# A change to a kernel

A Trainium2 kernel in Tile. Each change is traced through the code before it is run; then its result is given, and at the end why.

## The reference

~~~python
import numpy as np
import jax
import jax.numpy as jnp
def _softmax(x, axis=-1):
    return jax.nn.softmax(x, axis=axis)
def _gelu(x):
    return jax.nn.gelu(x, approximate=True)
def _silu(x):
    return jax.nn.silu(x)
def _sigmoid(x):
    return jax.nn.sigmoid(x)
def _layernorm(x, axis=-1, eps=1e-05):
    m = jnp.mean(x, axis=axis, keepdims=True)
    v = jnp.var(x, axis=axis, keepdims=True)
    return (x - m) / jnp.sqrt(v + eps)
def _scatter_add(tgt, idx, src, axis=0):
    return tgt.at[idx].add(src)
def _segment_sum(src, seg, n):
    return jax.ops.segment_sum(src, seg, n)
kernel_name = 'mk_sandwich_d1_jaxref_r4_d23767'
def setup_inputs(seed: int=0):
    np.random.seed(seed)
    _w = jnp.asarray
    def _L0_attn_setup():
        import jax, jax.numpy as jnp
        import numpy as np
        def log_g(x):
            return jnp.where(x >= 0, jnp.log(jax.nn.relu(x) + 0.5), -jax.nn.softplus(-x))
        key = jax.random.key(seed)
        k1, k2, k3 = jax.random.split(key, 3)
        B, S, D = (4, 1024, 512)
        D_INNER = int(D * 1.5)
        x = jax.random.normal(k1, (B, S, D), dtype=jnp.float32)
        w_hg = jax.random.normal(k2, (D, 2 * D_INNER), dtype=jnp.float32) * D ** (-0.5)
        w_out = jax.random.normal(k3, (D_INNER, D), dtype=jnp.float32) * D_INNER ** (-0.5)
        return {'x': x, 'w_hg': w_hg, 'w_out': w_out}
    _L0_attn_in = _L0_attn_setup()
    def _L0_ffn_setup():
        import jax, jax.numpy as jnp
        import numpy as np
        NUM_EXPERTS = 8
        TOP_K = 2
        EMB = 512
        MLP = 1024
        B, S = (4, 256)
        key = jax.random.key(seed)
        ks = jax.random.split(key, 5)
        scale_x = 1.0
        return {'x': jax.random.normal(ks[0], (B, S, EMB), dtype=jnp.float32), 'gate_kernel': jax.random.normal(ks[1], (EMB, NUM_EXPERTS), dtype=jnp.float32) / np.sqrt(EMB), 'w0_kernel': jax.random.normal(ks[2], (NUM_EXPERTS, EMB, MLP), dtype=jnp.float32) / np.sqrt(EMB), 'w1_kernel': jax.random.normal(ks[3], (NUM_EXPERTS, EMB, MLP), dtype=jnp.float32) / np.sqrt(EMB), 'wo_kernel': jax.random.normal(ks[4], (NUM_EXPERTS, MLP, EMB), dtype=jnp.float32) / np.sqrt(MLP)}
    _L0_ffn_in = _L0_ffn_setup()
    _d = {'L0_attn_x': _L0_attn_in['x'], 'L0_attn_w_hg': _L0_attn_in['w_hg'], 'L0_attn_w_out': _L0_attn_in['w_out'], 'L0_ffn_gate_kernel': _L0_ffn_in['gate_kernel'], 'L0_ffn_w0_kernel': _L0_ffn_in['w0_kernel'], 'L0_ffn_w1_kernel': _L0_ffn_in['w1_kernel'], 'L0_ffn_wo_kernel': _L0_ffn_in['wo_kernel']}
    _x0 = _d['L0_attn_x']
    _d['L0_attn_x'] = jax.random.normal(jax.random.fold_in(jax.random.key(seed), 1), (2, 1024, 512), dtype=_x0.dtype)
    del _x0
    return _d
def reference(L0_attn_x, L0_attn_w_hg, L0_attn_w_out, L0_ffn_gate_kernel, L0_ffn_w0_kernel, L0_ffn_w1_kernel, L0_ffn_wo_kernel):
    def _L0_attn_ref(x, w_hg, w_out):
        import jax, jax.numpy as jnp
        import numpy as np
        def log_g(x):
            return jnp.where(x >= 0, jnp.log(jax.nn.relu(x) + 0.5), -jax.nn.softplus(-x))
        hg = jnp.einsum('bsd,de->bse', x, w_hg)
        hidden, gate = jnp.split(hg, 2, axis=-1)
        log_coeffs = -jax.nn.softplus(gate)
        log_z = -jax.nn.softplus(-gate)
        log_values = log_z + log_g(hidden)
        a_star = jnp.cumsum(log_coeffs, axis=1)
        log_h = a_star + jax.lax.cumlogsumexp(log_values - a_star, axis=1)
        h = jnp.exp(log_h)
        out = jnp.einsum('bse,ed->bsd', h, w_out)
        return out
    def _L0_ffn_ref(x, gate_kernel, w0_kernel, w1_kernel, wo_kernel):
        import jax, jax.numpy as jnp
        import numpy as np
        NUM_EXPERTS = 8
        TOP_K = 2
        EMB = 512
        MLP = 1024
        B, S = (4, 256)
        gate_logits = jnp.einsum('bsd,de->bse', x, gate_kernel)
        top_k_weights, top_k_indices = jax.lax.top_k(gate_logits, TOP_K)
        top_k_weights = jax.nn.softmax(top_k_weights.astype(jnp.float32), axis=-1).astype(x.dtype)
        one_hot = jax.nn.one_hot(top_k_indices, NUM_EXPERTS, dtype=x.dtype)
        combine = jnp.einsum('bsk,bske->bse', top_k_weights, one_hot)
        h0 = jnp.einsum('bsd,edm->bsem', x, w0_kernel)
        h1 = jnp.einsum('bsd,edm->bsem', x, w1_kernel)
        inter = jax.nn.silu(h0) * h1
        out = jnp.einsum('bse,bsem,emd->bsd', combine, inter, wo_kernel)
        return out
    x = L0_attn_x
    x = x + _layernorm(_L0_attn_ref(_layernorm(x, axis=-1), L0_attn_w_hg, L0_attn_w_out), axis=-1)
    x = x + _layernorm(_L0_ffn_ref(_layernorm(x, axis=-1), L0_ffn_gate_kernel, L0_ffn_w0_kernel, L0_ffn_w1_kernel, L0_ffn_wo_kernel), axis=-1)
    return x
_drawn_inputs = setup_inputs
def setup_inputs(seed=0):
    import zlib
    import numpy as np
    out = dict(_drawn_inputs(seed))
    spreads = {}
    factors = {}
    for name, (base, spread) in spreads.items():
        noise = np.random.default_rng([zlib.crc32(name.encode()), seed]).standard_normal(out[name].shape)
        drawn = base * np.exp(spread * noise) if base else spread * noise
        out[name] = jnp.asarray(drawn.astype(out[name].dtype))
    for name, factor in factors.items():
        out[name] = (out[name] * factor).astype(out[name].dtype)
    return out
~~~

## The kernel

This version passes the check below.

~~~python
from contextlib import ExitStack
import concourse.bass as bass
import concourse.tile as tile
from concourse import mybir
from concourse.bass import ts
from concourse.masks import make_identity
from concourse._compat import with_exitstack
F32 = mybir.dt.float32
I32 = mybir.dt.int32
U32 = mybir.dt.uint32
AF = mybir.ActivationFunctionType
ALU = mybir.AluOpType
P = 128
EPS = 1e-5
@with_exitstack
def kernel_body(
    ctx: ExitStack,
    tc: tile.TileContext,
    x: bass.AP,
    w_hg: bass.AP,
    w_out: bass.AP,
    w_gate: bass.AP,
    w0: bass.AP,
    w1: bass.AP,
    wo: bass.AP,
    out: bass.AP,
):
    nc = tc.nc
    B, S, D = x.shape
    DI = w_out.shape[0]
    E = w_gate.shape[1]
    M = w0.shape[2]
    T = B * S
    CH = 512
    NB = T // CH
    BPS = S // CH
    NT = CH // P
    KD = D // P
    KE = DI // P
    KM = M // P
    G = 2
    NG = KM // G
    EG = 2
    NEG = KE // EG
    xf = x.rearrange("b s d -> (b s) d").rearrange("(n t p) d -> n p t d", p=P, t=NT)
    of = out.rearrange("b s d -> (b s) d").rearrange("(n t p) d -> n p t d", p=P, t=NT)
    const = ctx.enter_context(tc.tile_pool(name="const", bufs=1))
    wpool = ctx.enter_context(tc.tile_pool(name="wpool", bufs=NG))
    small = ctx.enter_context(tc.tile_pool(name="small", bufs=3))
    psum = ctx.enter_context(tc.tile_pool(name="psum", bufs=2, space=bass.MemoryType.PSUM))
    ident = const.tile([P, P], F32, tag="ident", name="ident")
    make_identity(nc, ident)
    eps = const.tile([P, 1], F32, tag="eps", name="eps")
    nc.gpsimd.memset(eps, EPS)
    iota_i = const.tile([P, E], I32, tag="iota_i", name="iota_i")
    nc.gpsimd.iota(iota_i, pattern=[[1, E]], base=0, channel_multiplier=0)
    iota = const.tile([P, E], F32, tag="iota", name="iota")
    nc.vector.tensor_copy(iota, iota_i)
    x_sb = [const.tile([P, NT, D], F32, tag=f"x{n}", name=f"x{n}") for n in range(NB)]
    yT = [const.tile([P, KD, CH], F32, tag=f"yT{n}", name=f"yT{n}") for n in range(NB)]
    comb = [const.tile([P, NT, E], F32, tag=f"comb{n}", name=f"comb{n}") for n in range(NB)]
    wg_sb = const.tile([P, KD, E], F32, tag="wg", name="wg_sb")
    def load_expert(e: int):
        t0, t1, t2 = [], [], []
        for g in range(NG):
            a = wpool.tile([P, KD, G * P], F32, tag="w0", name=f"w0_{e}_{g}")
            b = wpool.tile([P, KD, G * P], F32, tag="w1", name=f"w1_{e}_{g}")
            nc.sync.dma_start(a, w0[e, :, ts(g, G * P)].rearrange("(k p) m -> p k m", p=P))
            nc.sync.dma_start(b, w1[e, :, ts(g, G * P)].rearrange("(k p) m -> p k m", p=P))
            t0.append(a)
            t1.append(b)
        for g in range(NG):
            c = wpool.tile([P, G, D], F32, tag="wo", name=f"wo_{e}_{g}")
            nc.sync.dma_start(c, wo[e, ts(g, G * P), :].rearrange("(k p) d -> p k d", p=P))
            t2.append(c)
        return t0, t1, t2
    def ln_stats(tiles, name: str):
        mv = small.tile([P, NT, 2], F32, tag="mv", name=f"mv_{name}")
        for t, src in enumerate(tiles):
            st = small.tile([P, 6], F32, tag="bnst", name=f"bnst_{name}_{t}")
            nc.vector.bn_stats(st, src)
            nc.vector.bn_aggr(mv[:, t, :], st)
        rstd = small.tile([P, NT], F32, tag="rstd", name=f"rstd_{name}")
        nc.scalar.activation(rstd, mv[:, :, 1], AF.Sqrt, bias=eps)
        nc.vector.reciprocal(rstd, rstd)
        return mv, rstd
    with tc.tile_pool(name="win", bufs=1) as win, tc.tile_pool(name="wk", bufs=2) as wk:
        whg_sb = [win.tile([P, 2, KD, EG * P], F32, tag=f"whg{g}", name=f"whg{g}") for g in range(NEG)]
        wout_sb = win.tile([P, KE, D], F32, tag="wout", name="wout_sb")
        nc.sync.dma_start(x_sb[0], xf[0])
        for g in range(NEG):
            for half in range(2):
                (nc.sync, nc.scalar)[half].dma_start(
                    whg_sb[g][:, half],
                    w_hg[:, half * DI + g * EG * P : half * DI + (g + 1) * EG * P].rearrange(
                        "(k p) e -> p k e", p=P
                    ),
                )
        for n in range(1, NB):
            nc.sync.dma_start(x_sb[n], xf[n])
        nc.sync.dma_start(wout_sb, w_out.rearrange("(k p) d -> p k d", p=P))
        nc.sync.dma_start(wg_sb, w_gate.rearrange("(k p) e -> p k e", p=P))
        expert = load_expert(0)
        def normed_transposed(n: int, mv, rstd, dst, what: str):
            for t in range(NT):
                xn = wk.tile([P, D], F32, tag="xn", name=f"xn_{what}_{n}_{t}")
                nc.vector.tensor_scalar(
                    xn, x_sb[n][:, t, :], mv[:, t, 0:1], rstd[:, t : t + 1], ALU.subtract, ALU.mult
                )
                pt = psum.tile([P, KD, P], F32, tag="tp", name=f"pt_{what}_{n}_{t}")
                for k in range(KD):
                    nc.tensor.transpose(pt[:, k, :], xn[:, ts(k, P)], ident)
                nc.vector.tensor_copy(dst[:, :, ts(t, P)], pt)
        h_sb = {}
        def scan_block(n: int):
            mv, rstd = ln_stats([x_sb[n][:, t, :] for t in range(NT)], f"in_{n}")
            xT = wk.tile([P, KD, CH], F32, tag="xT", name=f"xT_{n}")
            normed_transposed(n, mv, rstd, xT, "in")
            h = wk.tile([P, KE, CH], F32, tag="h", name=f"h_{n}")
            h_sb[n] = h
            for ec in range(KE):
                ph = psum.tile([P, CH], F32, tag="pa", name=f"ph_{n}_{ec}")
                pg = psum.tile([P, CH], F32, tag="pb", name=f"pg_{n}_{ec}")
                for half, pp in ((1, pg), (0, ph)):
                    for k in range(KD):
                        nc.tensor.matmul(
                            pp,
                            whg_sb[ec // EG][:, half, k, ts(ec % EG, P)],
                            xT[:, k, :],
                            start=(k == 0),
                            stop=(k == KD - 1),
                        )
                z = wk.tile([P, CH], F32, tag="z", name=f"z_{n}_{ec}")
                c = wk.tile([P, CH], F32, tag="c", name=f"c_{n}_{ec}")
                s = wk.tile([P, CH], F32, tag="s", name=f"s_{n}_{ec}")
                nc.scalar.activation(z, pg, AF.Sigmoid)
                nc.scalar.activation(c, pg, AF.Sigmoid, scale=-1.0)
                nc.scalar.activation(s, ph, AF.Sigmoid)
                nc.vector.scalar_tensor_tensor(s, ph, 0.5, s, ALU.add, ALU.max)
                nc.vector.tensor_mul(z, z, s)
                first = n % BPS == 0
                nc.vector.tensor_tensor_scan(
                    h[:, ec, :],
                    c,
                    z,
                    0.0 if first else h_sb[n - 1][:, ec, CH - 1 : CH],
                    ALU.mult,
                    ALU.add,
                )
        def out_block(n: int):
            h = h_sb[n]
            for t in range(NT):
                po = psum.tile([P, D], F32, tag="po", name=f"pgru_{n}_{t}")
                for ec in range(KE):
                    nc.tensor.matmul(
                        po, h[:, ec, ts(t, P)], wout_sb[:, ec, :], start=(ec == 0), stop=(ec == KE - 1)
                    )
                st = small.tile([P, 6], F32, tag="bnst", name=f"bnst_gru_{n}_{t}")
                mv = small.tile([P, 2], F32, tag="mv1", name=f"mv_gru_{n}_{t}")
                rstd = small.tile([P, 1], F32, tag="rstd1", name=f"rstd_gru_{n}_{t}")
                nc.vector.bn_stats(st, po)
                nc.vector.bn_aggr(mv, st)
                nc.scalar.activation(rstd, mv[:, 1:2], AF.Sqrt, bias=eps)
                nc.vector.reciprocal(rstd, rstd)
                xn = wk.tile([P, D], F32, tag="xn", name=f"xn_gru_{n}_{t}")
                nc.vector.tensor_scalar(xn, po, mv[:, 0:1], rstd, ALU.subtract, ALU.mult)
                nc.vector.tensor_add(x_sb[n][:, t, :], x_sb[n][:, t, :], xn)
            mv, rstd = ln_stats([x_sb[n][:, t, :] for t in range(NT)], f"mid_{n}")
            normed_transposed(n, mv, rstd, yT[n], "mid")
            lg = small.tile([P, NT, E], F32, tag="lg", name=f"lg_{n}")
            mx = small.tile([P, NT, 8], F32, tag="mx", name=f"mx_{n}")
            ix = small.tile([P, NT, 8], U32, tag="ix", name=f"ix_{n}")
            for t in range(NT):
                pl = psum.tile([P, E], F32, tag="tp", name=f"pl_{n}_{t}")
                for k in range(KD):
                    nc.tensor.matmul(
                        pl, yT[n][:, k, ts(t, P)], wg_sb[:, k, :], start=(k == 0), stop=(k == KD - 1)
                    )
                nc.vector.tensor_copy(lg[:, t, :], pl)
                nc.vector.max(mx[:, t, :], lg[:, t, :])
                nc.vector.max_index(ix[:, t, :], mx[:, t, :], lg[:, t, :])
            fx = small.tile([P, NT, 2], F32, tag="fx", name=f"fx_{n}")
            nc.vector.tensor_copy(fx, ix[:, :, 0:2])
            df = small.tile([P, NT], F32, tag="df", name=f"df_{n}")
            nc.vector.tensor_sub(df, mx[:, :, 0], mx[:, :, 1])
            tw = small.tile([P, 2, NT], F32, tag="tw", name=f"tw_{n}")
            nc.scalar.activation(tw[:, 0, :], df, AF.Sigmoid)
            nc.scalar.activation(tw[:, 1, :], df, AF.Sigmoid, scale=-1.0)
            for t in range(NT):
                o2 = small.tile([P, E], F32, tag="o2", name=f"o2_{n}_{t}")
                nc.vector.tensor_scalar(
                    comb[n][:, t, :], iota, fx[:, t, 0:1], tw[:, 0, t : t + 1], ALU.is_equal, ALU.mult
                )
                nc.vector.tensor_scalar(o2, iota, fx[:, t, 1:2], tw[:, 1, t : t + 1], ALU.is_equal, ALU.mult)
                nc.vector.tensor_add(comb[n][:, t, :], comb[n][:, t, :], o2)
        scan_block(0)
        for n in range(1, NB):
            scan_block(n)
            out_block(n - 1)
        out_block(NB - 1)
    with tc.tile_pool(name="accp", bufs=1) as accp, tc.tile_pool(name="fk", bufs=2) as fk:
        acc = [accp.tile([P, NT, D], F32, tag=f"acc{n}", name=f"acc{n}") for n in range(NB)]
        def finish(n: int):
            mv, rstd = ln_stats([acc[n][:, t, :] for t in range(NT)], f"out_{n}")
            for t in range(NT):
                a = acc[n][:, t, :]
                nc.vector.tensor_scalar(a, a, mv[:, t, 0:1], rstd[:, t : t + 1], ALU.subtract, ALU.mult)
                nc.vector.tensor_add(a, a, x_sb[n][:, t, :])
                nc.sync.dma_start(of[n][:, t, :], a)
        for e in range(E):
            t0, t1, t2 = expert if e == 0 else load_expert(e)
            for n in range(NB):
                inter = []
                for m in range(KM):
                    p0 = psum.tile([P, CH], F32, tag="pa", name=f"p0_{e}_{n}_{m}")
                    p1 = psum.tile([P, CH], F32, tag="pb", name=f"p1_{e}_{n}_{m}")
                    for pp, w in ((p0, t0), (p1, t1)):
                        for k in range(KD):
                            nc.tensor.matmul(
                                pp,
                                w[m // G][:, k, ts(m % G, P)],
                                yT[n][:, k, :],
                                start=(k == 0),
                                stop=(k == KD - 1),
                            )
                    si = fk.tile([P, CH], F32, tag="si", name=f"si_{e}_{n}_{m}")
                    nc.scalar.activation(si, p0, AF.Silu)
                    it = fk.tile([P, CH], F32, tag="it", name=f"it_{e}_{n}_{m}", bufs=KM + 2)
                    nc.vector.tensor_mul(it, si, p1)
                    inter.append(it)
                for t in range(NT):
                    po = psum.tile([P, D], F32, tag="po", name=f"po_{e}_{n}_{t}")
                    for m in range(KM):
                        nc.tensor.matmul(
                            po,
                            inter[m][:, ts(t, P)],
                            t2[m // G][:, m % G, :],
                            start=(m == 0),
                            stop=(m == KM - 1),
                        )
                    a = acc[n][:, t, :]
                    cw = comb[n][:, t, e : e + 1]
                    if e == 0:
                        nc.vector.tensor_scalar(a, po, cw, None, ALU.mult)
                    else:
                        nc.vector.scalar_tensor_tensor(a, po, cw, a, ALU.mult, ALU.add)
                if e == E - 1:
                    finish(n)
_INS = [
    "L0_attn_x",
    "L0_attn_w_hg",
    "L0_attn_w_out",
    "L0_ffn_gate_kernel",
    "L0_ffn_w0_kernel",
    "L0_ffn_w1_kernel",
    "L0_ffn_wo_kernel",
]
_OUTS = [((2, 1024, 512), "float32")]
def kernel(**inputs):
    import numpy as _np
    import concourse.bacc as _bacc
    import concourse.tile as _tile
    from concourse import mybir as _mybir
    from concourse.bass_utils import run_bass_kernel_spmd as _run
    nc = _bacc.Bacc("TRN2", target_bir_lowering=False, num_devices=1)
    arrays, args = {}, []
    for name in _INS:
        a = _np.ascontiguousarray(inputs[name])
        arrays[f"in_{name}_dram"] = a
        args.append(nc.dram_tensor(f"in_{name}_dram", a.shape, _mybir.dt.from_np(a.dtype), kind="ExternalInput").ap())
    for i, (shape, dtype) in enumerate(_OUTS):
        dt = _mybir.dt.from_np(_np.dtype(dtype))
        args.append(nc.dram_tensor(f"out_{i}_dram", shape, dt, kind="ExternalOutput").ap())
    with _tile.TileContext(nc) as tc:
        kernel_body(tc, *args)
    r = _run(nc, [arrays], core_ids=[0])
    got = tuple(r.results[0][f"out_{i}_dram"] for i in range(len(_OUTS)))
    return got[0]
~~~

## The check

Each version is built for the chip and then run in the instruction-level simulator with its race detector on. The run must end, and the outputs must be finite and agree with the reference within bounds. A version can fail by a data race, a semaphore race, a deadlock, NaN or inf, wrong values, a read of memory that it has not written, or a refusal by the build. The simulator fills memory that was never written with NaN and refuses most reads of bytes that still belong to an earlier tile. Tile gives a tile its slot at its first write; tiles of one tag take their slots in the order in which the code first writes them, while other ready work may be reordered; a deadlock over slots is found when the kernel is built. The race detector takes semaphore waits and drains, with what follows from them, as order. Queue order serves between TensorE's matmuls and transposes, except in the row-tile case below; on another engine it does not order a compute instruction's write after an earlier compute instruction's read, whatever the distance. It also counts as data races, when nothing orders them, two engines on one PSUM bank and 32-partition quadrant, reads included; two matmuls from different row tiles of one tiling mode into one bank and quadrant; and two Pool instructions in which different Q7 cores both read or both write the same 16 partitions, the cores being counted from each operand's start partition. A wait on an engine's compute instruction covers its earlier compute instructions. Most reads of SBUF or PSUM bytes last written under another tensor's name are refused, padding included.

## Change 1, to the kernel above

~~~diff
--- before.py
+++ after.py
@@ -10,6 +10,8 @@
 U32 = mybir.dt.uint32
 AF = mybir.ActivationFunctionType
 ALU = mybir.AluOpType
+AX = mybir.AxisListType
+ET = mybir.EngineType
 P = 128
 EPS = 1e-5
 @with_exitstack
@@ -35,45 +37,70 @@
     NB = T // CH
     BPS = S // CH
     NT = CH // P
+    TT = T // P
     KD = D // P
     KE = DI // P
     KM = M // P
-    G = 2
-    NG = KM // G
     EG = 2
     NEG = KE // EG
+    HM = 512
+    NH = M // HM
+    KH = HM // P
+    NI = (2 * T + E * (P - 1)) // P
     xf = x.rearrange("b s d -> (b s) d").rearrange("(n t p) d -> n p t d", p=P, t=NT)
     of = out.rearrange("b s d -> (b s) d").rearrange("(n t p) d -> n p t d", p=P, t=NT)
+    xs = nc.dram_tensor("xs_scratch", (E * T, D), F32, kind="Internal").ap()
+    ys = nc.dram_tensor("ys_scratch", (NI * P, D), F32, kind="Internal").ap()
     const = ctx.enter_context(tc.tile_pool(name="const", bufs=1))
-    wpool = ctx.enter_context(tc.tile_pool(name="wpool", bufs=NG))
     small = ctx.enter_context(tc.tile_pool(name="small", bufs=3))
     psum = ctx.enter_context(tc.tile_pool(name="psum", bufs=2, space=bass.MemoryType.PSUM))
     ident = const.tile([P, P], F32, tag="ident", name="ident")
     make_identity(nc, ident)
+    ones = const.tile([P, P], F32, tag="ones", name="ones")
+    nc.gpsimd.memset(ones, 1.0)
+    before = const.tile([P, P], F32, tag="before", name="before")
+    nc.gpsimd.affine_select(
+        before, ones, pattern=[[1, P]], compare_op=ALU.is_gt, fill=0.0, base=0, channel_multiplier=-1
+    )
     eps = const.tile([P, 1], F32, tag="eps", name="eps")
     nc.gpsimd.memset(eps, EPS)
-    iota_i = const.tile([P, E], I32, tag="iota_i", name="iota_i")
-    nc.gpsimd.iota(iota_i, pattern=[[1, E]], base=0, channel_multiplier=0)
-    iota = const.tile([P, E], F32, tag="iota", name="iota")
-    nc.vector.tensor_copy(iota, iota_i)
+    def iota_f(shape, pattern, name: str):
+        i = const.tile(shape, I32, tag=f"{name}_i", name=f"{name}_i")
+        nc.gpsimd.iota(i, pattern=pattern, base=0, channel_multiplier=0)
+        f = const.tile(shape, F32, tag=name, name=name)
+        nc.vector.tensor_copy(f, i)
+        return f
+    iota = iota_f([P, NT, E], [[0, NT], [1, E]], "iota")
+    first_row = iota_f([P, NT, E], [[0, NT], [T, E]], "first_row")
+    thresholds = iota_f([P, E, TT], [[0, E], [P, TT]], "thresholds")
+    item_no = iota_f([P, NI, E], [[1, NI], [0, E]], "item_no")
     x_sb = [const.tile([P, NT, D], F32, tag=f"x{n}", name=f"x{n}") for n in range(NB)]
-    yT = [const.tile([P, KD, CH], F32, tag=f"yT{n}", name=f"yT{n}") for n in range(NB)]
-    comb = [const.tile([P, NT, E], F32, tag=f"comb{n}", name=f"comb{n}") for n in range(NB)]
     wg_sb = const.tile([P, KD, E], F32, tag="wg", name="wg_sb")
-    def load_expert(e: int):
-        t0, t1, t2 = [], [], []
-        for g in range(NG):
-            a = wpool.tile([P, KD, G * P], F32, tag="w0", name=f"w0_{e}_{g}")
-            b = wpool.tile([P, KD, G * P], F32, tag="w1", name=f"w1_{e}_{g}")
-            nc.sync.dma_start(a, w0[e, :, ts(g, G * P)].rearrange("(k p) m -> p k m", p=P))
-            nc.sync.dma_start(b, w1[e, :, ts(g, G * P)].rearrange("(k p) m -> p k m", p=P))
-            t0.append(a)
-            t1.append(b)
-        for g in range(NG):
-            c = wpool.tile([P, G, D], F32, tag="wo", name=f"wo_{e}_{g}")
-            nc.sync.dma_start(c, wo[e, ts(g, G * P), :].rearrange("(k p) d -> p k d", p=P))
-            t2.append(c)
-        return t0, t1, t2
+    hot = [const.tile([P, TT, E], F32, tag=f"hot{c}", name=f"hot{c}") for c in range(2)]
+    tw = const.tile([P, 2, TT], F32, tag="tw", name="tw")
+    row = const.tile([P, 2, TT], F32, tag="row", name="row")
+    row_i = const.tile([P, 2, TT], I32, tag="row_i", name="row_i")
+    zeros = const.tile([P, D], F32, tag="zeros", name="zeros")
+    nc.gpsimd.memset(zeros, 0.0)
+    for e in range(E):
+        nc.gpsimd.dma_start(xs[e * T : e * T + P, :], zeros)
+    taken = const.tile([P, E], F32, tag="taken", name="taken")
+    nc.gpsimd.memset(taken, 0.0)
+    def weight_tiles(pool, i: int):
+        a = [pool.tile([P, KD, HM], F32, tag=f"w0_{i}_{g}", name=f"w0_{i}_{g}") for g in range(NH)]
+        b = [pool.tile([P, KD, HM], F32, tag=f"w1_{i}_{g}", name=f"w1_{i}_{g}") for g in range(NH)]
+        c = [pool.tile([P, KH, D], F32, tag=f"wo_{i}_{g}", name=f"wo_{i}_{g}") for g in range(NH)]
+        return a, b, c
+    def load_weights(tiles, e):
+        a, b, c = tiles
+        for g in range(NH):
+            for t, w in ((a[g], w0), (b[g], w1)):
+                nc.sync.dma_start(
+                    t, w[e, :, ts(g, HM)].rearrange("o (k p) m -> p (o k) m", p=P)
+                )
+        for g in range(NH):
+            nc.sync.dma_start(c[g], wo[e, ts(g, HM), :].rearrange("o (k p) d -> p (o k) d", p=P))
+    weights = [weight_tiles(const, 0), None]
     def ln_stats(tiles, name: str):
         mv = small.tile([P, NT, 2], F32, tag="mv", name=f"mv_{name}")
         for t, src in enumerate(tiles):
@@ -100,10 +127,11 @@
             nc.sync.dma_start(x_sb[n], xf[n])
         nc.sync.dma_start(wout_sb, w_out.rearrange("(k p) d -> p k d", p=P))
         nc.sync.dma_start(wg_sb, w_gate.rearrange("(k p) e -> p k e", p=P))
-        expert = load_expert(0)
+        load_weights(weights[0], slice(0, 1))
         def normed_transposed(n: int, mv, rstd, dst, what: str):
-            for t in range(NT):
-                xn = wk.tile([P, D], F32, tag="xn", name=f"xn_{what}_{n}_{t}")
+            kept = []
+            for t in range(NT):
+                xn = wk.tile([P, D], F32, tag=f"xn_{what}", name=f"xn_{what}_{n}_{t}", bufs=(2, NT)[what == "mid"])
                 nc.vector.tensor_scalar(
                     xn, x_sb[n][:, t, :], mv[:, t, 0:1], rstd[:, t : t + 1], ALU.subtract, ALU.mult
                 )
@@ -111,10 +139,12 @@
                 for k in range(KD):
                     nc.tensor.transpose(pt[:, k, :], xn[:, ts(k, P)], ident)
                 nc.vector.tensor_copy(dst[:, :, ts(t, P)], pt)
+                kept.append(xn)
+            return kept
         h_sb = {}
         def scan_block(n: int):
             mv, rstd = ln_stats([x_sb[n][:, t, :] for t in range(NT)], f"in_{n}")
-            xT = wk.tile([P, KD, CH], F32, tag="xT", name=f"xT_{n}")
+            xT = wk.tile([P, KD, CH], F32, tag="xT", name=f"xT_{n}", bufs=1)
             normed_transposed(n, mv, rstd, xT, "in")
             h = wk.tile([P, KE, CH], F32, tag="h", name=f"h_{n}")
             h_sb[n] = h
@@ -162,11 +192,12 @@
                 nc.vector.bn_aggr(mv, st)
                 nc.scalar.activation(rstd, mv[:, 1:2], AF.Sqrt, bias=eps)
                 nc.vector.reciprocal(rstd, rstd)
-                xn = wk.tile([P, D], F32, tag="xn", name=f"xn_gru_{n}_{t}")
+                xn = wk.tile([P, D], F32, tag="xn_gru", name=f"xn_gru_{n}_{t}")
                 nc.vector.tensor_scalar(xn, po, mv[:, 0:1], rstd, ALU.subtract, ALU.mult)
                 nc.vector.tensor_add(x_sb[n][:, t, :], x_sb[n][:, t, :], xn)
             mv, rstd = ln_stats([x_sb[n][:, t, :] for t in range(NT)], f"mid_{n}")
-            normed_transposed(n, mv, rstd, yT[n], "mid")
+            yT = wk.tile([P, KD, CH], F32, tag="yT", name=f"yT_{n}", bufs=1)
+            y = normed_transposed(n, mv, rstd, yT, "mid")
             lg = small.tile([P, NT, E], F32, tag="lg", name=f"lg_{n}")
             mx = small.tile([P, NT, 8], F32, tag="mx", name=f"mx_{n}")
             ix = small.tile([P, NT, 8], U32, tag="ix", name=f"ix_{n}")
@@ -174,7 +205,7 @@
                 pl = psum.tile([P, E], F32, tag="tp", name=f"pl_{n}_{t}")
                 for k in range(KD):
                     nc.tensor.matmul(
-                        pl, yT[n][:, k, ts(t, P)], wg_sb[:, k, :], start=(k == 0), stop=(k == KD - 1)
+                        pl, yT[:, k, ts(t, P)], wg_sb[:, k, :], start=(k == 0), stop=(k == KD - 1)
                     )
                 nc.vector.tensor_copy(lg[:, t, :], pl)
                 nc.vector.max(mx[:, t, :], lg[:, t, :])
@@ -183,69 +214,184 @@
             nc.vector.tensor_copy(fx, ix[:, :, 0:2])
             df = small.tile([P, NT], F32, tag="df", name=f"df_{n}")
             nc.vector.tensor_sub(df, mx[:, :, 0], mx[:, :, 1])
-            tw = small.tile([P, 2, NT], F32, tag="tw", name=f"tw_{n}")
-            nc.scalar.activation(tw[:, 0, :], df, AF.Sigmoid)
-            nc.scalar.activation(tw[:, 1, :], df, AF.Sigmoid, scale=-1.0)
-            for t in range(NT):
-                o2 = small.tile([P, E], F32, tag="o2", name=f"o2_{n}_{t}")
-                nc.vector.tensor_scalar(
-                    comb[n][:, t, :], iota, fx[:, t, 0:1], tw[:, 0, t : t + 1], ALU.is_equal, ALU.mult
-                )
-                nc.vector.tensor_scalar(o2, iota, fx[:, t, 1:2], tw[:, 1, t : t + 1], ALU.is_equal, ALU.mult)
-                nc.vector.tensor_add(comb[n][:, t, :], comb[n][:, t, :], o2)
+            mine = slice(n * NT, (n + 1) * NT)
+            nc.scalar.activation(tw[:, 0, mine], df, AF.Sigmoid)
+            nc.scalar.activation(tw[:, 1, mine], df, AF.Sigmoid, scale=-1.0)
+            for c in range(2):
+                nc.vector.tensor_tensor(
+                    hot[c][:, mine, :], iota, fx[:, :, c : c + 1].to_broadcast([P, NT, E]), ALU.is_equal
+                )
+            both = small.tile([P, NT, E], F32, tag="both", name=f"both_{n}")
+            nc.vector.tensor_add(both, hot[0][:, mine, :], hot[1][:, mine, :])
+            pr = psum.tile([P, NT, E], F32, tag="tp", name=f"pr_{n}")
+            for t in range(NT):
+                sofar = small.tile([P, E], F32, tag="sofar", name=f"sofar_{n}_{t}", bufs=NT + 1)
+                nc.vector.tensor_copy(sofar, taken)
+                nc.tensor.matmul(pr[:, t, :], before, both[:, t, :], start=True, stop=False)
+                nc.tensor.matmul(pr[:, t, :], ones, sofar, start=False, stop=True)
+                nc.vector.tensor_add(taken, taken, both[:, t, :])
+            rank = small.tile([P, NT, E], F32, tag="rank", name=f"rank_{n}")
+            nc.vector.tensor_add(rank, pr, first_row)
+            for c in range(2):
+                pick = small.tile([P, NT, E], F32, tag="pick", name=f"pick_{n}_{c}")
+                nc.vector.tensor_mul(pick, rank, hot[c][:, mine, :])
+                nc.vector.tensor_reduce(row[:, c, mine], pick, AX.X, ALU.add)
+            nc.vector.tensor_copy(row_i[:, :, mine], row[:, :, mine])
+            for t in range(NT):
+                for c in range(2):
+                    nc.gpsimd.indirect_dma_start(
+                        xs,
+                        bass.IndirectOffsetOnAxis(ap=row_i[:, c, n * NT + t : n * NT + t + 1], axis=0),
+                        y[t],
+                        None,
+                    )
         scan_block(0)
         for n in range(1, NB):
             scan_block(n)
             out_block(n - 1)
         out_block(NB - 1)
-    with tc.tile_pool(name="accp", bufs=1) as accp, tc.tile_pool(name="fk", bufs=2) as fk:
-        acc = [accp.tile([P, NT, D], F32, tag=f"acc{n}", name=f"acc{n}") for n in range(NB)]
-        def finish(n: int):
-            mv, rstd = ln_stats([acc[n][:, t, :] for t in range(NT)], f"out_{n}")
-            for t in range(NT):
-                a = acc[n][:, t, :]
+        pc = psum.tile([P, E], F32, tag="tp", name="pc")
+        nc.tensor.matmul(pc, ones, taken, start=True, stop=True)
+        full = small.tile([P, E, TT], F32, tag="full", name="full", bufs=1)
+        nc.vector.tensor_tensor(full, pc.unsqueeze(2).to_broadcast([P, E, TT]), thresholds, ALU.is_gt)
+        count = small.tile([P, E], F32, tag="count", name="count", bufs=1)
+        nc.vector.tensor_reduce(count, full, AX.X, ALU.add)
+        nc.vector.tensor_scalar(count[:, 0:1], count[:, 0:1], 1.0, None, ALU.max)
+        end = small.tile([P, E], F32, tag="end", name="end", bufs=1)
+        nc.vector.tensor_tensor_scan(end, ones[:, 0:E], count, 0.0, ALU.mult, ALU.add)
+        by = const.tile([P, 4, E], F32, tag="by", name="by")
+        shift, last, cut, late = (by[:, i, :] for i in range(4))
+        nc.vector.tensor_sub(shift, end, count)
+        nc.vector.scalar_tensor_tensor(shift, shift, float(P), first_row[:, 0, :], ALU.mult, ALU.subtract)
+        nc.vector.tensor_scalar(last, pc, -float(P), 0.0, ALU.add, ALU.max)
+        nc.vector.tensor_scalar(cut, count, -1.0, float(P), ALU.add, ALU.mult)
+        nc.vector.tensor_sub(late, cut, last)
+        nc.vector.tensor_scalar(late, late, 0.0, None, ALU.max)
+        nc.vector.tensor_add(last, last, first_row[:, 0, :])
+        nc.vector.tensor_add(cut, cut, first_row[:, 0, :])
+        step = small.tile([P, 2, E], F32, tag="step", name="step", bufs=1)
+        nc.vector.tensor_copy(step, by[:, 0:2, :])
+        nc.vector.tensor_sub(step[:, :, 0 : E - 1], by[:, 0:2, 0 : E - 1], by[:, 0:2, 1:E])
+        later = small.tile([P, NI, E], F32, tag="later", name="later", bufs=1)
+        nc.vector.tensor_tensor(later, end.unsqueeze(1).to_broadcast([P, NI, E]), item_no, ALU.is_gt)
+        table = small.tile([P, 2, NI], F32, tag="table", name="table", bufs=1)
+        nc.vector.tensor_reduce(table[:, 0, :], later, AX.X, ALU.add)
+        nc.vector.tensor_scalar(table[:, 0, :], table[:, 0, :], -1.0, float(E), ALU.mult, ALU.add)
+        nc.vector.tensor_scalar(table[:, 0, :], table[:, 0, :], float(E - 1), None, ALU.min)
+        table_i = const.tile([P, 2, NI], I32, tag="table_i", name="table_i")
+        nc.vector.tensor_copy(table_i[:, 0, :], table[:, 0, :])
+        for i in range(2):
+            part = small.tile([P, NI, E], F32, tag="part", name=f"part{i}")
+            nc.vector.tensor_mul(part, later, step[:, i : i + 1, :].to_broadcast([P, NI, E]))
+            nc.vector.tensor_reduce(table[:, i, :], part, AX.X, ALU.add)
+        nc.vector.scalar_tensor_tensor(
+            table[:, 0, :], item_no[:, :, 0], float(P), table[:, 0, :], ALU.mult, ALU.subtract
+        )
+        nc.vector.tensor_tensor(table[:, 0, :], table[:, 0, :], table[:, 1, :], ALU.min)
+        nc.vector.tensor_copy(table_i[:, 1, :], table[:, 0, :])
+    where_i = const.tile([P, 2, TT], I32, tag="where_i", name="where_i")
+    for c in range(2):
+        def of_expert(what, name: str):
+            pick = small.tile([P, TT, E], F32, tag="pick2", name=f"pick2_{name}_{c}")
+            nc.vector.tensor_mul(pick, hot[c], what.unsqueeze(1).to_broadcast([P, TT, E]))
+            r = small.tile([P, TT], F32, tag=name, name=f"{name}_{c}")
+            nc.vector.tensor_reduce(r, pick, AX.X, ALU.add)
+            return r
+        is_late = of_expert(cut, "cut")
+        nc.vector.tensor_tensor(is_late, row[:, c, :], is_late, ALU.is_ge)
+        nc.vector.tensor_mul(is_late, is_late, of_expert(late, "late"))
+        at = of_expert(shift, "shift")
+        nc.vector.tensor_add(at, at, row[:, c, :])
+        nc.vector.tensor_add(at, at, is_late)
+        nc.vector.tensor_copy(where_i[:, c, :], at)
+    with tc.tile_pool(name="wpool", bufs=1) as wpool, tc.tile_pool(name="fk", bufs=2) as fk:
+        weights[1] = weight_tiles(wpool, 1)
+        xT = {}
+        def fetch(j: int):
+            at = nc.values_load(
+                table_i[0:1, 1, j : j + 1], engines=[ET.Activation], min_val=0, max_val=E * T - P
+            )
+            xi = fk.tile([P, D], F32, tag="xi", name=f"xi_{j}")
+            nc.scalar.dma_start(xi, xs[bass.ds(at, P), :])
+            if j > 0:
+                e = nc.values_load(table_i[0:1, 0, j : j + 1], engines=[ET.SP], min_val=0, max_val=E - 1)
+                load_weights(weights[j % 2], bass.ds(e, 1))
+            return xi
+        def turned(j: int, xi):
+            pt = psum.tile([P, KD, P], F32, tag="tp", name=f"pt_x_{j}")
+            for k in range(KD):
+                nc.tensor.transpose(pt[:, k, :], xi[:, ts(k, P)], ident)
+            t = fk.tile([P, KD, P], F32, tag="xTi", name=f"xTi_{j}")
+            nc.vector.tensor_copy(t, pt)
+            xT[j] = t
+        def up(j: int):
+            a, b, _ = weights[j % 2]
+            halves = []
+            for g in range(NH):
+                p0 = psum.tile([P, HM], F32, tag="pa", name=f"p0_{j}_{g}")
+                p1 = psum.tile([P, HM], F32, tag="pb", name=f"p1_{j}_{g}")
+                for pp, w in ((p0, a[g]), (p1, b[g])):
+                    for k in range(KD):
+                        nc.tensor.matmul(
+                            pp, xT[j][:, k, :], w[:, k, :], start=(k == 0), stop=(k == KD - 1)
+                        )
+                si = fk.tile([P, HM], F32, tag="si", name=f"si_{j}_{g}")
+                nc.scalar.activation(si, p0, AF.Silu)
+                it = fk.tile([P, HM], F32, tag="it", name=f"it_{j}_{g}", bufs=4)
+                nc.vector.tensor_mul(it, si, p1)
+                halves.append(it)
+            return halves
+        def down(j: int, halves):
+            c = weights[j % 2][2]
+            po = psum.tile([P, D], F32, tag="po", name=f"po_{j}")
+            for g in range(NH):
+                pt = psum.tile([P, KH, P], F32, tag="tp", name=f"pt_h_{j}_{g}")
+                for k in range(KH):
+                    nc.tensor.transpose(pt[:, k, :], halves[g][:, ts(k, P)], ident)
+                hT = fk.tile([P, KH, P], F32, tag="hT", name=f"hT_{j}_{g}", bufs=4)
+                nc.scalar.copy(hT, pt)
+                for k in range(KH):
+                    nc.tensor.matmul(
+                        po,
+                        hT[:, k, :],
+                        c[g][:, k, :],
+                        start=(g == 0 and k == 0),
+                        stop=(g == NH - 1 and k == KH - 1),
+                    )
+            yo = fk.tile([P, D], F32, tag="yo", name=f"yo_{j}")
+            nc.vector.tensor_copy(yo, po)
+            nc.scalar.dma_start(ys[ts(j, P), :], yo)
+        turned(0, fetch(0))
+        xi = fetch(1)
+        for j in range(NI):
+            halves = up(j)
+            if j + 1 < NI:
+                turned(j + 1, xi)
+            down(j, halves)
+            if j + 2 < NI:
+                xi = fetch(j + 2)
+        for n in range(NB):
+            acc = []
+            for t in range(NT):
+                g = n * NT + t
+                got = []
+                for c in range(2):
+                    yc = fk.tile([P, D], F32, tag=f"y{c}", name=f"y{c}_{g}", bufs=NT + 1)
+                    nc.gpsimd.indirect_dma_start(
+                        yc, None, ys, bass.IndirectOffsetOnAxis(ap=where_i[:, c, g : g + 1], axis=0)
+                    )
+                    got.append(yc)
+                nc.vector.tensor_scalar(got[0], got[0], tw[:, 0, g : g + 1], None, ALU.mult)
+                nc.vector.scalar_tensor_tensor(
+                    got[0], got[1], tw[:, 1, g : g + 1], got[0], ALU.mult, ALU.add
+                )
+                acc.append(got[0])
+            mv, rstd = ln_stats(acc, f"out_{n}")
+            for t in range(NT):
+                a = acc[t]
                 nc.vector.tensor_scalar(a, a, mv[:, t, 0:1], rstd[:, t : t + 1], ALU.subtract, ALU.mult)
                 nc.vector.tensor_add(a, a, x_sb[n][:, t, :])
                 nc.sync.dma_start(of[n][:, t, :], a)
-        for e in range(E):
-            t0, t1, t2 = expert if e == 0 else load_expert(e)
-            for n in range(NB):
-                inter = []
-                for m in range(KM):
-                    p0 = psum.tile([P, CH], F32, tag="pa", name=f"p0_{e}_{n}_{m}")
-                    p1 = psum.tile([P, CH], F32, tag="pb", name=f"p1_{e}_{n}_{m}")
-                    for pp, w in ((p0, t0), (p1, t1)):
-                        for k in range(KD):
-                            nc.tensor.matmul(
-                                pp,
-                                w[m // G][:, k, ts(m % G, P)],
-                                yT[n][:, k, :],
-                                start=(k == 0),
-                                stop=(k == KD - 1),
-                            )
-                    si = fk.tile([P, CH], F32, tag="si", name=f"si_{e}_{n}_{m}")
-                    nc.scalar.activation(si, p0, AF.Silu)
-                    it = fk.tile([P, CH], F32, tag="it", name=f"it_{e}_{n}_{m}", bufs=KM + 2)
-                    nc.vector.tensor_mul(it, si, p1)
-                    inter.append(it)
-                for t in range(NT):
-                    po = psum.tile([P, D], F32, tag="po", name=f"po_{e}_{n}_{t}")
-                    for m in range(KM):
-                        nc.tensor.matmul(
-                            po,
-                            inter[m][:, ts(t, P)],
-                            t2[m // G][:, m % G, :],
-                            start=(m == 0),
-                            stop=(m == KM - 1),
-                        )
-                    a = acc[n][:, t, :]
-                    cw = comb[n][:, t, e : e + 1]
-                    if e == 0:
-                        nc.vector.tensor_scalar(a, po, cw, None, ALU.mult)
-                    else:
-                        nc.vector.scalar_tensor_tensor(a, po, cw, a, ALU.mult, ALU.add)
-                if e == E - 1:
-                    finish(n)
 _INS = [
     "L0_attn_x",
     "L0_attn_w_hg",
~~~

### Trace

1. Hunks in order, no judgement yet.
 - Header: aliases `AX`, `ET`.
 - Constants: `TT`=16, `HM`=512, `NH`=2, `KH`=4, `NI`=(4096+1016)//128=39. DRAM scratch `xs` (16384 rows) and `ys` (4992 rows). New constants `ones`, `before`, four iotas, `hot`, `tw`, `row`, `row_i`, `zeros`, `taken`. Weights become two fixed sets.
 - `normed_transposed`: tags `xn_in`, `xn_mid` (4 slots); it returns the tiles. `xT` and `yT` get one slot.
 - `out_block`: the `comb` build becomes ranks (`pr`, tag `tp`) and 32 scatters into `xs`.
 - After the blocks: tables of expert, start row and output row.
 - Last phase: 39 items of 128 rows with register-addressed loads, then gathers from `ys`.

2. Space, bytes per partition.
 - `const`: ident/ones/before 1536, eps 32, iota pairs 256+256+1024+2496, x 32768, wg 128, hot 1024, tw/row/row_i 384, zeros 2048, taken 32, weights 6×8192=49152, by 128, table_i 320, where_i 128. Sum 91712.
 - `small`: about 11200, with part 3744, pick2 1536, later 1248.
 - `win`: 3×8192+12288=36864.
 - `wk`: 4096+8192+4096+8192+8192+24576+12288=69632.
 - First phase: 209408. The Trainium skill puts the usable size near 208 KiB, so about 3,400 remain. The old version, summed the same way, is 212160, so the new one is smaller.
 - Second phase: 91712+11200+49152+53248=205312. PSUM stays at four tags times two banks.

3. Do ranks come out right? `before` keeps 1 where m−p>0, so `before.T @ both` counts earlier tokens in the tile. `ones` with `sofar` adds all earlier tiles' totals over partitions. At n=0, t=0 `taken` is the zero memset; at t=1 it holds tile 0. `sofar` is copied before `taken` is updated, and its five slots cover the four tiles. Counts stay far below 2^24, hence exact in fp32.

4. Four groups share the bank of `pr`. Does a later `start=True` spoil an earlier group? The Trainium skill's PSUM page says `first_mm` clears bits over the bank and not data, and only groups open together suffer. Here `start=True, stop=False` is followed at once by its closing matmul before the next t, on one engine. The data of closed groups survives.

5. Row and table arithmetic. `full` counts thresholds 0,128,...,1920 below the expert's count, giving ceil(cnt/128), at most 16. `count[0]` is raised to at least 1. `end` is a running sum, as `ones*state+count`.
 - Item j of expert e0: `later` is 1 for e>=e0, and `step` telescopes to `by[e0]`. Start row is min((j−start)·128+e0·2048, last).
 - j=0: expert 0, row 0, which matches `load_weights(weights[0], slice(0, 1))`.
 - Example cnt=300: windows 0, 128, then min(256,172)=172. Ranks >=256 get `late`=256−172=84, so rank 256 lands at item offset 256+84=340, that is window 2 position 84. Row 172+84=256 agrees.
 - j past the end: `later` is all 0, so expert min(8,7)=7 and row min(128j,0)=0. Both are in range, and those `ys` rows are not gathered.
 - Is NI enough? If all experts are used, the sum is at most floor(5112/128)=39. If expert 0 is empty, (4096+7·127)//128+1=39. It fits, and the highest row 7·2048+1920=16256 equals `max_val`.

6. Are all `xs` bytes written before they are read? For cnt>=128 every window lies within ranks 0..cnt−1, which were scattered. For cnt<128 the window is the first 128 rows, filled by `nc.gpsimd.dma_start(xs[e * T : e * T + P, :], zeros)`. An unused expert's region is not fetched, and padding items read rows 0..127, which are zeroed. `ys` rows for used items all come from `ys[ts(j, P), :]` stores.

7. Order through DRAM. Zero fills must precede scatters, scatters precede `nc.scalar.dma_start(xi, xs[...])`, and `ys` stores precede gathers. The Trainium skill's DMA page says that two DMAs on one queue are not ordered, so completion waits are needed. The code writes none. The tensors come from `nc.dram_tensor`, not a tile pool. Are they tracked? The framework traces RAW, WAR and WAW per instruction and claims all semaphores; its wording names tile access history, and no printed line shows whether a raw internal tensor joins it. If it does, whole-tensor indirect accesses and the dynamic slice overlap and get ordered. This point stays open, as unseen builder behaviour.

8. Operands.
 - `indirect_dma_start(xs, offset, y[t], None)` follows out, out_offset, in, in_offset; the index is [128,1] I32, and issue is from GpSimd. Rows are unique within one scatter, since ranks for one expert differ and regions are disjoint.
 - GpSimd touches only SBUF and DRAM: memset, iota, `affine_select`, DMA.
 - `full` and `rank` each have one PSUM input; `hT` is copied from PSUM by ScalarE, which is allowed.
 - Weight loads view [1,512,512] as p (o k) m, giving [128,4,512], matching `a[g]`. `wo` is [1,512,512] and gives [128,4,512].
 - Registers load on ACT for `at` and on SP for `e`, the engines that issue the DMAs. All accumulations are fp32.

9. Slots and cycles. `xn_mid` has 4 slots and is held by transposes and scatters; block n+1 waits for block n's scatters, which need only block n's ranks. `yT`'s single slot is freed by the gate matmuls.
 - Last phase: xi_0 and xi_1 are fetched; at j=0 `turned(1, xi)` precedes `fetch(2)`, whose slot was freed by `turned(0)`. Middle j=20: `fetch(22)` reloads set 0 after `down(20)`, in code order, a tracked WAR. End: j=37 turns 38 and fetches nothing; j=38 only runs up and down.
 - ACT queue: `hT` copies, the `ys` store waiting on `yo`, then the next fetch; none waits on later ACT work.
 - Gathers: `y0` has 5 slots. Block 0 holds 4, and g=5 waits for block 0's final store, which needs only g=0..3. No cycle.

10. FFN values. `up` gives [tokens, 512] from `xT[j]` as stationary operand; `down` transposes four 128-column chunks, and `c[g][:, k, :]` is row g·512+k·128+p, matching. `got[0]*tw0 + got[1]*tw1` equals the old combine. `po` is one group from g=0,k=0 to g=1,k=3; transposes between go to other banks. `tw`, `where_i` and `x_sb` live in `const` and survive the first pools.

11. Weighing. The arithmetic, bounds, coverage, space and slots all close. The riskiest new access is `xs[bass.ds(at, P), :]` after the scatters. The line `xs = nc.dram_tensor(...)` gives both accesses one tensor for dependency tracking, though whether it is tracked is not printed. A data race there would be the first failure if untracked. The forecast is a pass, with that as the main reserve.

Verdict before the run: it passes the check (chance of passing: 70 in 100).

### Result

The version passed the check. It also gave the right result on a Trainium2 chip.

## Why change 1 passed

A near version produced NaN or inf:

~~~text
NonfiniteError: xs_scratch has 3072 nan elements, 4.6875%
~~~

From that version to this one:

~~~diff
--- before.py
+++ after.py
@@ -81,4 +81,8 @@
     row = const.tile([P, 2, TT], F32, tag="row", name="row")
     row_i = const.tile([P, 2, TT], I32, tag="row_i", name="row_i")
+    zeros = const.tile([P, D], F32, tag="zeros", name="zeros")
+    nc.gpsimd.memset(zeros, 0.0)
+    for e in range(E):
+        nc.gpsimd.dma_start(xs[e * T : e * T + P, :], zeros)
     taken = const.tile([P, E], F32, tag="taken", name="taken")
     nc.gpsimd.memset(taken, 0.0)
@@ -256,12 +260,17 @@
         end = small.tile([P, E], F32, tag="end", name="end", bufs=1)
         nc.vector.tensor_tensor_scan(end, ones[:, 0:E], count, 0.0, ALU.mult, ALU.add)
-        shift = const.tile([P, E + 1], F32, tag="shift", name="shift")
-        nc.vector.memset(shift, 0.0)
-        nc.vector.tensor_sub(shift[:, 0:E], end, count)
-        nc.vector.scalar_tensor_tensor(
-            shift[:, 0:E], shift[:, 0:E], float(P), first_row[:, 0, :], ALU.mult, ALU.subtract
-        )
-        step = small.tile([P, E], F32, tag="step", name="step", bufs=1)
-        nc.vector.tensor_sub(step, shift[:, 0:E], shift[:, 1 : E + 1])
+        by = const.tile([P, 4, E], F32, tag="by", name="by")
+        shift, last, cut, late = (by[:, i, :] for i in range(4))
+        nc.vector.tensor_sub(shift, end, count)
+        nc.vector.scalar_tensor_tensor(shift, shift, float(P), first_row[:, 0, :], ALU.mult, ALU.subtract)
+        nc.vector.tensor_scalar(last, pc, -float(P), 0.0, ALU.add, ALU.max)
+        nc.vector.tensor_scalar(cut, count, -1.0, float(P), ALU.add, ALU.mult)
+        nc.vector.tensor_sub(late, cut, last)
+        nc.vector.tensor_scalar(late, late, 0.0, None, ALU.max)
+        nc.vector.tensor_add(last, last, first_row[:, 0, :])
+        nc.vector.tensor_add(cut, cut, first_row[:, 0, :])
+        step = small.tile([P, 2, E], F32, tag="step", name="step", bufs=1)
+        nc.vector.tensor_copy(step, by[:, 0:2, :])
+        nc.vector.tensor_sub(step[:, :, 0 : E - 1], by[:, 0:2, 0 : E - 1], by[:, 0:2, 1:E])
         later = small.tile([P, NI, E], F32, tag="later", name="later", bufs=1)
         nc.vector.tensor_tensor(later, end.unsqueeze(1).to_broadcast([P, NI, E]), item_no, ALU.is_gt)
@@ -270,18 +279,29 @@
         nc.vector.tensor_scalar(table[:, 0, :], table[:, 0, :], -1.0, float(E), ALU.mult, ALU.add)
         nc.vector.tensor_scalar(table[:, 0, :], table[:, 0, :], float(E - 1), None, ALU.min)
-        nc.vector.tensor_mul(later, later, step.unsqueeze(1).to_broadcast([P, NI, E]))
-        nc.vector.tensor_reduce(table[:, 1, :], later, AX.X, ALU.add)
+        table_i = const.tile([P, 2, NI], I32, tag="table_i", name="table_i")
+        nc.vector.tensor_copy(table_i[:, 0, :], table[:, 0, :])
+        for i in range(2):
+            part = small.tile([P, NI, E], F32, tag="part", name=f"part{i}")
+            nc.vector.tensor_mul(part, later, step[:, i : i + 1, :].to_broadcast([P, NI, E]))
+            nc.vector.tensor_reduce(table[:, i, :], part, AX.X, ALU.add)
         nc.vector.scalar_tensor_tensor(
-            table[:, 1, :], item_no[:, :, 0], float(P), table[:, 1, :], ALU.mult, ALU.subtract
+            table[:, 0, :], item_no[:, :, 0], float(P), table[:, 0, :], ALU.mult, ALU.subtract
         )
-        table_i = const.tile([P, 2, NI], I32, tag="table_i", name="table_i")
-        nc.vector.tensor_copy(table_i, table)
+        nc.vector.tensor_tensor(table[:, 0, :], table[:, 0, :], table[:, 1, :], ALU.min)
+        nc.vector.tensor_copy(table_i[:, 1, :], table[:, 0, :])
     where_i = const.tile([P, 2, TT], I32, tag="where_i", name="where_i")
     for c in range(2):
-        pick = small.tile([P, TT, E], F32, tag="pick2", name=f"pick2_{c}")
-        nc.vector.tensor_mul(pick, hot[c], shift[:, 0:E].unsqueeze(1).to_broadcast([P, TT, E]))
-        at = small.tile([P, TT], F32, tag="at", name=f"at_{c}")
-        nc.vector.tensor_reduce(at, pick, AX.X, ALU.add)
+        def of_expert(what, name: str):
+            pick = small.tile([P, TT, E], F32, tag="pick2", name=f"pick2_{name}_{c}")
+            nc.vector.tensor_mul(pick, hot[c], what.unsqueeze(1).to_broadcast([P, TT, E]))
+            r = small.tile([P, TT], F32, tag=name, name=f"{name}_{c}")
+            nc.vector.tensor_reduce(r, pick, AX.X, ALU.add)
+            return r
+        is_late = of_expert(cut, "cut")
+        nc.vector.tensor_tensor(is_late, row[:, c, :], is_late, ALU.is_ge)
+        nc.vector.tensor_mul(is_late, is_late, of_expert(late, "late"))
+        at = of_expert(shift, "shift")
         nc.vector.tensor_add(at, at, row[:, c, :])
+        nc.vector.tensor_add(at, at, is_late)
         nc.vector.tensor_copy(where_i[:, c, :], at)
     with tc.tile_pool(name="wpool", bufs=1) as wpool, tc.tile_pool(name="fk", bufs=2) as fk:
~~~

The easiest place to break is `nc.scalar.dma_start(xi, xs[bass.ds(at, P), :])`. It always reads 128 rows, while the scatters write only as many rows per expert as there are tokens.

The near run shows this: 3072 elements are 6 rows of 512, and 4.6875% makes the access 65536 elements, one 128×512 window. So 122 of its rows had been written. Likely it was an expert's tail window; the message names neither expert nor item.

Three things now keep a window on written rows. With at least 128 tokens, `tensor_scalar(last, pc, -float(P), 0.0, ALU.add, ALU.max)` and the `ALU.min` with `table[:, 1, :]` pull the tail window back to the last 128 written rows. `cut` and `late` move the later ranks' output rows to match. With fewer tokens, the window starts at the region's first row, and `nc.gpsimd.dma_start(xs[e * T : e * T + P, :], zeros)` has filled it. For items past `end`, `later` is all zero, so the minimum is 0 and rows 0 to 127 are read, also filled.

The rule, that memory never written is NaN, is the checker's; the message shows it firing on `xs_scratch`.

The trace in hindsight. The forecast was right. Steps 5 and 6 decided it: the clamp, the `late` shift and the zero fill. The recounted figures hold: 209408, 205312 and 212160 bytes, 39 items, row 16256, offset 340.

Step 6, "An unused expert's region is not fetched": false for expert 0, whose `count` is raised to 1, so item 0 fetches its zeroed rows 0 to 127.

Step 9, "g=5 waits for block 0's final store": it reuses the slot of g=0, freed by that block's first output store.

Step 7 rested on unseen tracking of raw DRAM tensors. The passing run shows no race reported on `xs` or `ys`; the right chip result is a separate observation.

To carry over. When rows are scattered to a scratch tensor and read back in fixed 128-row windows, check each expert's tail, an expert with fewer than 128 rows, and items past the end. Every row must be written, and the output index must follow a moved window.
